# A change to a kernel

A Trainium2 kernel in Tile. Each change is traced through the code before it is run; then its result is given, and at the end why.

## The inputs

From the reference program:

~~~python
kernel_name = 'mk_conv_preact_d4_conv_nchw128_c5f77c'
~~~

The reference program's inputs, by name, type and shape:

~~~text
x: float32 [8, 128, 56, 56]
L0_conv_W_qkv: float32 [128, 384]
L0_conv_b_qkv: float32 [384]
L0_conv_lepe_w: float32 [128, 1, 3, 3]
L0_conv_lepe_b: float32 [128]
L0_conv_W_o: float32 [128, 128]
L0_conv_b_o: float32 [128]
L1_conv_gamma: float32 [128]
L1_conv_beta: float32 [128]
L1_conv_w_in: float32 [256, 128]
L1_conv_b_in: float32 [256]
L1_conv_w_ih: float32 [512, 256]
L1_conv_b_ih: float32 [512]
L1_conv_w_hh: float32 [512, 512]
L1_conv_b_hh: float32 [512]
L1_conv_w_out: float32 [128, 512]
L1_conv_b_out: float32 [128]
L2_conv_w3: float32 [128, 128, 3, 3]
L2_conv_w1: float32 [128, 128]
L2_conv_b: float32 [128, 128]
L3_conv_w1: float32 [128, 128, 3, 3]
L3_conv_w2: float32 [128, 128, 3, 3]
L3_conv_gamma1: float32 [128]
L3_conv_beta1: float32 [128]
L3_conv_mean1: float32 [128]
L3_conv_var1: float32 [128]
L3_conv_gamma2: float32 [128]
L3_conv_beta2: float32 [128]
L3_conv_mean2: float32 [128]
L3_conv_var2: float32 [128]
~~~

## The kernel

This version passes the check below. Parts that the changes do not touch are left out, as marked.

~~~python
import itertools
from contextlib import ExitStack
import numpy as np
import concourse.bass as bass
import concourse.tile as tile
from concourse import mybir
from concourse._compat import with_exitstack
F32 = mybir.dt.float32
I32 = mybir.dt.int32
U32 = mybir.dt.uint32
AF = mybir.ActivationFunctionType
ALU = mybir.AluOpType
AX = mybir.AxisListType
PSUM = bass.MemoryType.PSUM
P = 128
B = 8
HW = 56
NPX = HW * HW
NW = 7
WS = 8
NWIN = NW * NW
# ... lines 22 to 28 stand in the diff
KI, KH = RIN // P, RH // P
PW = HW + 2
EPS = 1e-5
NCH = 28
TC = NPX // NCH
WARM = 64
CL = P // 4
SEAM = 4e-6
@with_exitstack
def conv_stack_kernel(ctx: ExitStack, tc: tile.TileContext, a: dict, out: bass.AP):
    nc = tc.nc
    const = ctx.enter_context(tc.tile_pool(name="const", bufs=1))
    xpool = ctx.enter_context(tc.tile_pool(name="x", bufs=1))
    small = ctx.enter_context(tc.tile_pool(name="small", bufs=2))
# ... lines 43 to 58 stand in the diff
    nc.vector.memset(eps, EPS)
    def inv_std(var, n, name):
        sd = small.tile([P, n], F32, name=f"sd_{name}", tag=f"sd{n}")
        nc.scalar.activation(sd, var, AF.Sqrt, bias=eps)
        r = small.tile([P, n], F32, name=f"r_{name}", tag=f"r{n}")
        nc.vector.reciprocal(r, sd)
        return sd, r
    def channel_stats(b, mv, name):
        st = small.tile([P, NBLK, 6], F32, name=f"st_{name}", tag="st")
        for i in range(NBLK):
            nc.vector.bn_stats(st[:, i, :], X[:, b, i * BLK : (i + 1) * BLK])
        nc.vector.bn_aggr(mv, st.rearrange("p i s -> p (i s)"))
    def group_stats(mean, var, n, psum, tag, name):
        pm = psum.tile([P, n], F32, name=f"pm_{name}", tag=tag)
        nc.tensor.matmul(pm, gavg, mean, start=True, stop=True)
        gm = small.tile([P, n], F32, name=f"gm_{name}", tag=f"gm{n}")
        nc.vector.tensor_copy(gm, pm)
        d = small.tile([P, n], F32, name=f"d_{name}", tag=f"d{n}")
        nc.vector.tensor_sub(d, mean, gm)
        e = small.tile([P, n], F32, name=f"e_{name}", tag=f"e{n}")
        nc.vector.tensor_mul(e, d, d)
        nc.vector.tensor_add(e, e, var)
        pv = psum.tile([P, n], F32, name=f"pv_{name}", tag=tag)
        nc.tensor.matmul(pv, gavg, e, start=True, stop=True)
        return gm, d, pv
    def group_norm(b, psum, tag, name, mv=None):
        if mv is None:
            mv = small.tile([P, 2], F32, name=f"mv_{name}", tag="mv")
            channel_stats(b, mv, name)
        gm, _, pv = group_stats(mv[:, 0:1], mv[:, 1:2], 1, psum, tag, name)
        _, r = inv_std(pv, 1, name)
# ... lines 90 to 130 stand in the diff
        nc.scalar.dma_start(m1, a["m1"])
        w1 = const.tile([P, P], F32, name="w1")
        nc.scalar.dma_start(w1, a["w1_t"])
        bmat = const.tile([P, P], F32, name="bmat")
        nc.scalar.dma_start(bmat, a["L2_conv_b"])
        bsum = const.tile([P, 1], F32, name="bsum")
        nc.vector.tensor_reduce(bsum, bmat, AX.X, ALU.add)
        nc.vector.tensor_mul(w1, w1, m1)
        def vec3(name):
            t = const.tile([P, 1], F32, name=f"v3_{name}", tag=f"v3_{name}")
            nc.scalar.dma_start(t, a["L3_conv_" + name].rearrange("(p o) -> p o", o=1))
            return t
        bn = []
        for n in ("1", "2"):
            ga, be, me, va = (vec3(x + n) for x in ("gamma", "beta", "mean", "var"))
            _, s = inv_std(va, 1, f"l3_{n}")
            sc = const.tile([P, 1], F32, name=f"bns{n}", tag=f"bns{n}")
            nc.vector.tensor_mul(sc, s, ga)
            sh = const.tile([P, 1], F32, name=f"bnh{n}", tag=f"bnh{n}")
# ... lines 150 to 240 stand in the diff
        ps_1 = pre.enter_context(tc.tile_pool(name="ps_1", bufs=1, space=PSUM))
        win_t = c1.tile([P, RIN], F32, name="win_t")
        nc.sync.dma_start(win_t, a["w_in_t"])
        wih = c1.tile([P, KI, RH], F32, name="wih")
        nc.sync.dma_start(wih, a["w_ih_t"].rearrange("(k p) h -> p k h", p=P))
        whh = c1.tile([P, KH, RH], F32, name="whh")
        nc.sync.dma_start(whh, a["w_hh_t"].rearrange("(k p) h -> p k h", p=P))
        wout = c1.tile([P, KH, P], F32, name="wout")
        nc.sync.dma_start(wout, a["w_out_t"].rearrange("(k p) o -> p k o", p=P))
        def vec(name, n):
            t = c1.tile([P, n], F32, name=f"v_{name}", tag=f"v_{name}")
# ... lines 252 to 258 left out
        for m in range(KI):
            pb = ps_1.tile([P, 1], F32, name=f"pbeta_{m}", tag="pa")
            nc.tensor.matmul(pb, win_t[:, m * P : (m + 1) * P], beta, start=True, stop=True)
            nc.vector.tensor_add(bine[:, m : m + 1], pb, bin_[:, m : m + 1])
        mv = c1.tile([P, B, 2], F32, name="mv1")
        for b in range(B):
            channel_stats(b, mv[:, b, :], f"l1_{b}")
        mean = c1.tile([P, B], F32, name="mean1")
        nc.vector.tensor_copy(mean, mv[:, :, 0])
        var = c1.tile([P, B], F32, name="var1")
        nc.vector.tensor_copy(var, mv[:, :, 1])
        gm, d, pv = group_stats(mean, var, B, ps_1, "pa", "l1")
        sd, r = inv_std(pv, B, "l1")
# ... lines 272 to 274 left out
        nc.vector.tensor_reduce(mu, t, AX.X, ALU.add)
        nc.vector.tensor_scalar(mu, mu, 1.0 / B, None, ALU.mult)
        nc.vector.tensor_scalar(t, t, mu, None, ALU.subtract)
# ... lines 278 to 283 left out
        nc.vector.tensor_reduce(vb, vr, AX.X, ALU.add)
        nc.vector.tensor_scalar(vb, vb, 1.0 / B, None, ALU.mult)
        _, rb = inv_std(vb, 1, "l1b")
        nc.vector.tensor_mul(rb, rb, gamma)
        scl = c1.tile([P, B], F32, name="scl")
        nc.vector.tensor_scalar(scl, r, rb, None, ALU.mult)
        ctr = c1.tile([P, B], F32, name="ctr")
        nc.vector.scalar_tensor_tensor(ctr, sd, mu, gm, ALU.mult, ALU.add)
        pre.close()
        fast = ExitStack()
        row = fast.enter_context(tc.tile_pool(name="row", bufs=2))
        ps_r = fast.enter_context(tc.tile_pool(name="ps_r", bufs=2, space=PSUM))
        ps_a = fast.enter_context(tc.tile_pool(name="ps_a", bufs=2, space=PSUM))
        Xc = X.rearrange("p b (c t) -> p t c b", t=TC)
        seam = row.tile([P, KH, NCH - 1, B], F32, name="seam", bufs=1)
        kept = dram.tile([WARM, P, KH, NCH, B], F32, name="kept")
# ... lines 300 to 303 left out
        def prepare(s):
            src = Xc[:, pixel(s) : pixel(s) + 2, :, :]
            xn = row.tile([P, 2, NCH, B], F32, name=f"xn_{s}", tag="xn")
            for t in range(2):
                nc.gpsimd.tensor_tensor(
                    xn[:, t], src[:, t],
                    ctr.rearrange("p (o b) -> p o b", o=1).broadcast_to((P, NCH, B)), ALU.subtract,
                )
                nc.gpsimd.tensor_tensor(
                    xn[:, t], xn[:, t],
                    scl.rearrange("p (o b) -> p o b", o=1).broadcast_to((P, NCH, B)), ALU.mult,
                )
            inp = row.tile([P, KI, 2, NCH, B], F32, name=f"inp_{s}", tag="inp")
            for m in range(KI):
                pi = ps_a.tile([P, 2, NCH, B], F32, name=f"pi_{s}_{m}", tag="pi")
                nc.tensor.matmul(pi, win_t[:, m * P : (m + 1) * P], xn, start=True, stop=True)
                th = row.tile([P, 2, NCH, B], F32, name=f"th_{s}_{m}", tag="th")
                nc.scalar.activation(th, pi, AF.Tanh, bias=bine[:, m : m + 1])
                nc.vector.scalar_tensor_tensor(
                    inp[:, m], pi, bine[:, m : m + 1], th, ALU.add, ALU.subtract,
                )
            return inp
        def recall(s):
            g = row.tile([P, KH, NCH, B], F32, name=f"g_{s}", tag="g", bufs=4)
            nc.sync.dma_start(g, kept[known(s)])
            return g
        def step(s, x, prev, hs, between=None):
            ps = [ps_r.tile([P, 2, NCH, B], F32, name=f"ps_{s}_{f}", tag=f"ps{f}") for f in range(2)]
            fresh = known(s) is None
            def mm(f, ks, h):
                for i in range(2):
                    m = 2 * f + i
                    for k in ks:
# ... lines 337 to 346 left out
            if s < WARM:
                g = row.tile([P, KH, NCH, B], F32, name=f"gk_{s}", tag="gk", bufs=4)
                for m in range(KH):
                    nc.vector.tensor_scalar(g[:, m], ps[m // 2][:, m % 2], bg[:, m : m + 1], None, ALU.add)
# ... lines 351 to 354 left out
            for f in range(2):
                if prev:
                    mm(f, (2, 3), True)
                if fresh:
                    for i in range(2):
                        m = 2 * f + i
                        nc.scalar.activation(hs[f][:, s % 2, i], ps[f][:, i], AF.Tanh, bias=bg[:, m : m + 1])
                else:
                    v = row.tile([P, 2, NCH, B], F32, name=f"v_{s}_{f}", tag=f"v{f}")
                    nc.vector.tensor_tensor(v, ps[f], x[:, 2 * f : 2 * f + 2], ALU.add)
                    nc.scalar.activation(hs[f][:, s % 2], v, AF.Tanh)
        def outputs(s, hs):
            dst = Xc[:, pixel(s) : pixel(s) + 2, :, :]
            po = ps_a.tile([P, 2, NCH, B], F32, name=f"po_{s}", tag="po")
            def part(ks):
                for k in ks:
                    nc.tensor.matmul(po, wout[:, k, :], hs[k // 2][:, :, k % 2], start=(k == 0), stop=(k == KH - 1))
            def end():
                part((2, 3))
                for t in range(2):
                    nc.vector.scalar_tensor_tensor(dst[:, t], po[:, t], bout, dst[:, t], ALU.add, ALU.add)
            return [lambda: part((0, 1)), end]
        with tc.manual_schedule(engines={mybir.EngineType.PE}):
            END = WARM + TC
            x, prev, todo = prepare(0), None, []
            for s in range(0, END, 2):
                hs = [row.tile([P, 2, 2, NCH, B], F32, name=f"hs{f}_{s}", tag=f"hs{f}", bufs=3) for f in range(2)]
                for t in range(2):
                    if known(s) is not None:
                        x = recall(s + t)
                    if todo:
                        todo.pop(0)()
                    step(s + t, x, hs if t else prev, hs)
                    if t == 0 and s + 2 < END and known(s + 2) is None:
                        nxt = prepare(s + 2)
                x, prev = nxt, hs
                if s >= WARM:
                    todo = outputs(s, hs)
                if s + 2 == WARM:
                    first = [row.tile([P, 2, 2, NCH, B], F32, name=f"first{f}", tag=f"hs{f}", bufs=3) for f in range(2)]
# ... lines 395 to 406 left out
        held = c1.tile([P, 1], F32, name="held")
        nc.vector.tensor_reduce(held, seam.rearrange("p k c b -> p (k c b)"), AX.X, ALU.min)
# ... lines 409 to 411 left out
        nc.tensor.matmul(pn, held, ones, start=True, stop=True)
# ... lines 413 to 415 left out
        flag = nc.values_load(broken[0:1, 0:1], min_val=0, max_val=1,
                              skip_runtime_bounds_check_because="the result of a comparison")
# ... lines 418 to 421 left out
    with ExitStack() as l2:
        c2 = l2.enter_context(tc.tile_pool(name="c2", bufs=1))
        ps_g = l2.enter_context(tc.tile_pool(name="ps_g", bufs=2, space=PSUM))
# ... lines 425 to 432 left out
        def normed(b, pad, name, mv=None):
            gm, r = group_norm(b, ps_g, "pg", name, mv)
# ... lines 435 to 445 left out
        def spread(b):
            pad = pads2[b % 2]
            normed(b, pad, f"l2_{b}")
            flat = pad.rearrange("p u v -> p (u v)")
# ... lines 450 to 458 left out
        def layer2(b):
            pad = pads2[b % 2]
            rows = g3.rearrange("p r (u v) -> p r u v", v=PW)
            for i in range(NBLK):
                cols = slice(i * BLK, (i + 1) * BLK)
# ... lines 464 to 504 left out
        for i in range(2):
            e = c3.tile([P, WS, PW], F32, name=f"edge{i}", tag=f"edge{i}")
            nc.gpsimd.memset(e[:, :, 0:PW:PW - 1], 0.0)
            edges.append(e)
        def column_sums(v, rows, img):
            d = [img[:, :, k : k + 2 * H2 - 1 : 2] for k in range(4)]
            nc.gpsimd.tensor_tensor(v[:, 0, rows, :], d[0], d[2], ALU.subtract)
            nc.vector.tensor_tensor(v[:, 1, rows, :], d[1], d[2], ALU.add)
            nc.vector.tensor_tensor(v[:, 2, rows, :], d[2], d[1], ALU.subtract)
            nc.gpsimd.tensor_tensor(v[:, 3, rows, :], d[1], d[3], ALU.subtract)
        def conv3(u, v, i, name):
            pc = ps_w.tile([P, 4, 256], F32, name=name, tag="pw")
            m = [pc[:, k, : WS * H2].rearrange("p (y x) -> p y x", x=H2) for k in range(4)]
            for k in (1, 2, 0, 3):
                for dy in range(3):
                    nc.tensor.matmul(
                        m[k], u[:, dy, k, :], v[:, k, i * WS + dy : i * WS + dy + WS, :],
                        start=(dy == 0), stop=(dy == 2),
                    )
            c = blk.tile([P, WS, H2], F32, name=f"c_{name}", tag="c")
            nc.scalar.copy(c, m[1])
            t = blk.tile([P, 2, WS, H2], F32, name=f"t_{name}", tag="t")
            nc.vector.tensor_tensor(t[:, 0], c, m[2], ALU.add)
            nc.vector.tensor_tensor(t[:, 1], c, m[2], ALU.subtract)
            y = blk.tile([P, WS, H2, 2], F32, name=f"y_{name}", tag="yy")
            nc.vector.tensor_tensor(y[:, :, :, 0], t[:, 0], m[0], ALU.add)
            nc.vector.tensor_tensor(y[:, :, :, 1], t[:, 1], m[3], ALU.subtract)
            return y.rearrange("p y x o -> p y (x o)")
        def prepare(b):
            end = {}
            mv = small.tile([P, 2], F32, name=f"mv3_{b}", tag="mv")
            def norm():
                gm, r = normed(b, pad3, f"l3_{b}", mv)
                sh = small.tile([P, 1], F32, name=f"sh_{b}", tag="sh")
                nc.vector.tensor_mul(sh, gm, r)
                nc.vector.tensor_sub(sh, bn[1][1], sh)
                end.update(r=r, sh=sh)
            half = HW // 2
            sums = lambda y: column_sums(va, slice(1 + y, 1 + y + half), pad3[:, 1 + y : 1 + y + half, :])
            stats = lambda: channel_stats(b, mv, f"l3_{b}")
            return end, [stats, norm, lambda: sums(0), lambda: sums(half)]
        def layer3(b, end):
            then, steps = prepare(b + 1) if b + 1 < B else (None, [])
            for i in range(NBLK):
                y = conv3(ua, va, i, f"pc3a_{b}_{i}")
                mid = edges[(b * NBLK + i) % len(edges)]
                nc.scalar.activation(mid[:, :, 1 : 1 + HW], y, AF.Relu, bias=bn[0][1], scale=bn[0][0])
                column_sums(vb, slice(1 + i * WS, 1 + (i + 1) * WS), mid)
                if i == NBLK - 2 and steps:
                    steps.pop(0)()
            for i in range(NBLK):
                cols = slice(i * BLK, (i + 1) * BLK)
                y = conv3(ub, vb, i, f"pc3b_{b}_{i}")
                u = blk.tile([P, WS, HW], F32, name=f"u_{b}_{i}", tag="u")
                nc.scalar.activation(u, y, AF.Identity, bias=end["sh"], scale=bn[1][0])
                u = u.rearrange("p u v -> p (u v)")
                nc.vector.scalar_tensor_tensor(u, X[:, b, cols], end["r"], u, ALU.mult, ALU.add)
                y = blk.tile([P, BLK], F32, name=f"y_{b}_{i}", tag="y")
                nc.vector.scalar_tensor_tensor(y, u, 0.0, X[:, b, cols], ALU.max, ALU.add)
                nc.sync.dma_start(out[b][:, cols], y)
                if steps:
                    steps.pop(0)()
            return then
        end, steps = prepare(0)
        for step in steps:
# ... lines 570 to 572 left out
def sequential_rnn(tc, a, X, c1, win_t, wih, whh, wout, bine, bg, bout, ctr, scl):
    nc = tc.nc
    with ExitStack() as st:
        seq = st.enter_context(tc.tile_pool(name="seq", bufs=1))
        row = st.enter_context(tc.tile_pool(name="seqrow", bufs=2))
        ps_r = st.enter_context(tc.tile_pool(name="sps_r", bufs=1, space=PSUM))
        ps_h = st.enter_context(tc.tile_pool(name="sps_h", bufs=1, space=PSUM))
        ps_a = st.enter_context(tc.tile_pool(name="sps_a", bufs=2, space=PSUM))
        _sequential_rnn(tc, a, X, seq, row, ps_r, ps_h, ps_a, win_t, wih, whh, wout, bine, bg, bout, ctr, scl)
def _sequential_rnn(tc, a, X, c1, row, ps_r, ps_h, ps_a, win_t, wih, whh, wout, bine, bg, bout, ctr, scl):
    nc = tc.nc
    xg = [c1.tile([P, HW, KH, B], F32, name=f"xg{i}", tag=f"xg{i}") for i in range(2)]
    hs = [
        [c1.tile([P, HW, 2, 32], F32, name=f"hs{i}{f}", tag=f"hs{i}{f}") for f in range(2)]
# ... lines 587 to 592 left out
    RB = HW * B
    uid = itertools.count()
    def gate_inputs(off, dst):
        u = next(uid)
        state = {}
        def norm():
            xn = row.tile([P, HW, B], F32, name=f"xn_{u}", tag="xn")
            view = xn.rearrange("p t b -> p b t")
            nc.gpsimd.tensor_tensor(
                view, X[:, :, bass.ds(off, HW)],
                ctr.rearrange("p (b o) -> p b o", o=1).broadcast_to((P, B, HW)), ALU.subtract,
            )
            nc.gpsimd.tensor_tensor(
                xn, xn, scl.rearrange("p (o b) -> p o b", o=1).broadcast_to((P, HW, B)), ALU.mult
            )
            state["xn"] = xn.rearrange("p t b -> p (t b)")
            state["inp"] = row.tile([P, KI, RB], F32, name=f"inp_{u}", tag="inp")
        def shrink(m):
            pi = ps_a.tile([P, RB], F32, name=f"pi_{u}_{m}", tag="pa")
            nc.tensor.matmul(pi, win_t[:, m * P : (m + 1) * P], state["xn"], start=True, stop=True)
            th = row.tile([P, RB], F32, name=f"th_{u}_{m}", tag="th")
            nc.scalar.activation(th, pi, AF.Tanh, bias=bine[:, m : m + 1])
            nc.vector.scalar_tensor_tensor(
                state["inp"][:, m, :], pi, bine[:, m : m + 1], th, ALU.add, ALU.subtract
            )
        def gate_mm(m, k):
            if k == 0:
                state[m] = ps_a.tile([P, HW, B], F32, name=f"pg_{u}_{m}", tag="pa")
# ... lines 621 to 625 left out
            if k == KI - 1:
                nc.scalar.activation(dst[:, :, m, :], state[m], AF.Identity, bias=bg[:, m : m + 1])
        steps = [norm] + [lambda m=m: shrink(m) for m in range(KI)]
        steps += [lambda m=m, k=k: gate_mm(m, k) for m in range(KH) for k in range(KI)]
        return steps
    def outputs(off, h):
        u = next(uid)
        state = {}
        def mm(k):
            if k == 0:
                state["po"] = ps_a.tile([P, HW, B], F32, name=f"po_{u}", tag="pa")
            nc.tensor.matmul(state["po"], wout[:, k, :], h[k // 2][:, :, k % 2, :B], start=(k == 0), stop=(k == KH - 1))
            if k == KH - 1:
                xr = X[:, :, bass.ds(off, HW)]
                nc.vector.scalar_tensor_tensor(
                    xr, state["po"].rearrange("p t b -> p b t"), bout, xr, ALU.add, ALU.add
                )
        return [lambda k=k: mm(k) for k in range(KH)]
    def recur(i, between):
        u = next(uid)
        todo = list(between)
        every = HW / max(1, len(todo))
        for t in range(HW):
            src, at = (hs[i], t - 1) if t else (hs[1 - i], HW - 1)
            pa = [ps_r.tile([P, RH // 2], F32, name=f"pa_{u}_{t}_{f}", tag=f"pa{f}") for f in range(2)]
            for f in range(2):
                for k in range(KH):
                    nc.tensor.matmul(
                        pa[f][32 * k : 32 * k + 32, :], src[k // 2][:, at, k % 2, :],
                        whh[:, k, f * (RH // 2) : (f + 1) * (RH // 2)], start=True, stop=True,
                    )
            for f in range(2):
                part = row.tile([P, RH // 2], F32, name=f"part_{u}_{t}_{f}", tag=f"part{f}")
                nc.vector.tensor_copy(part, pa[f])
                ph = ps_h.tile([P, 2, B], F32, name=f"ph_{u}_{t}_{f}", tag=f"ph{f}")
                for m in range(2):
                    nc.tensor.matmul(ph[:, m, :], part[:, m * P : (m + 1) * P], hsum, start=True, stop=True)
                g = row.tile([P, 2, B], F32, name=f"g_{u}_{t}_{f}", tag=f"g{f}")
                nc.vector.tensor_add(g, ph, xg[i][:, t, 2 * f : 2 * f + 2, :])
                nc.scalar.activation(hs[i][f][:, t, :, :B], g, AF.Tanh)
            while todo and (len(between) - len(todo)) * every <= t:
                todo.pop(0)()
        for step in todo:
            step()
    def row_pair(off, last):
        recur(0, gate_inputs(off + HW, xg[1]))
        recur(1, outputs(off, hs[0]) + ([] if last else gate_inputs(off + 2 * HW, xg[0])))
        for step in outputs(off + HW, hs[1]):
            step()
    for step in gate_inputs(0, xg[0]):
        step()
    npair = HW // 2
# ... lines 678 to 744 stand in the diff
    ch = np.arange(P)
    one = np.float32
# ... lines 747 to 755 stand in the diff
        "w_out_t": g["L1_conv_w_out"].T[:, ORDER],
        "w3_c": np.stack([w3[r, :, :, :, r, :] for r in range(4)]).transpose(3, 1, 2, 0, 4).reshape(3 * CL, 3, 4, CL),
        "w1_t": g["L2_conv_w1"].T[ORDER][:, ORDER],
        "w1c_t": conv(g["L3_conv_w1"]),
# ... lines 760 to 767 stand in the diff
    for name in ("b_qkv", "lepe_b"):
        a["L0_conv_" + name] = g["L0_conv_" + name]
    a["L0_conv_W_qkv"] = g["L0_conv_W_qkv"][ORDER]
    a["L0_conv_W_o"] = g["L0_conv_W_o"][:, ORDER]
    a["L0_conv_b_o"] = g["L0_conv_b_o"][ORDER]
    for name in ("b_in", "b_ih", "b_hh"):
        a["L1_conv_" + name] = g["L1_conv_" + name]
    for name in ("gamma", "beta", "b_out"):
        a["L1_conv_" + name] = g["L1_conv_" + name][ORDER]
    a["L2_conv_b"] = g["L2_conv_b"][ORDER]
# ... lines 778 to 780 left out
    return {k: np.ascontiguousarray(v) for k, v in a.items()}
def kernel(**inputs):
# ... lines 783 to 786 left out
    for name, v in _layouts(inputs).items():
        arrays[f"in_{name}_dram"] = v
        aps[name] = nc.dram_tensor(f"in_{name}_dram", v.shape, mybir.dt.from_np(v.dtype), kind="ExternalInput").ap()
# ... lines 790 to 793 left out
    y = r.results[0]["out_0_dram"].reshape(B, P, HW, HW)
    return y[:, np.argsort(ORDER)]
~~~

## The check

Each version is built for the chip and then run in the instruction-level simulator with its race detector on. The run must end, and the outputs must be finite and agree with the reference within bounds. A version can fail by a data race, a semaphore race, a deadlock, NaN or inf, wrong values, a read of memory that it has not written, or a refusal by the build. The simulator fills memory that was never written with NaN and refuses most reads of bytes that still belong to an earlier tile. Tile gives a tile its slot at its first write; tiles of one tag take their slots in the order in which the code first writes them, while other ready work may be reordered; a deadlock over slots is found when the kernel is built.

## Change 1, to the kernel above

~~~diff
--- before.py
+++ after.py
@@ -22,7 +22,6 @@
 WPX = WS * WS
 BLK = NW * WPX
 NBLK = NPX // BLK
-HEADS = 8
 TOPK = 4
 QSCALE = 128.0 ** -0.5
 RIN, RH = 256, 512
@@ -43,16 +42,13 @@
     dram = ctx.enter_context(tc.tile_pool(name="dram", bufs=1, space=bass.MemoryType.DRAM))
     X = xpool.tile([P, B, NPX], F32, name="X")
     xkeep = dram.tile([B, P, NPX], F32, name="xkeep")
-    def load_const(name, shape):
-        t = const.tile(shape, F32, name=f"c_{name}", tag=f"c_{name}")
+    def load_const(name, shape, pool=None):
+        t = (pool or const).tile(shape, F32, name=f"c_{name}", tag=f"c_{name}")
         nc.scalar.dma_start(t, a[name])
         return t
     for b in range(2):
         nc.sync.dma_start(X[:, b, :], a["x"][b])
-    ident = load_const("ident", [P, P])
     gavg = load_const("gavg", [P, P])
-    hmask = load_const("hmask", [P, HEADS])
-    pmask = load_const("pmask", [P, 2])
     for b in range(2, B):
         nc.sync.dma_start(X[:, b, :], a["x"][b])
     eps = const.tile([P, 1], F32, name="eps")
@@ -90,41 +86,44 @@
         return gm, r
     with ExitStack() as l0:
         c0 = l0.enter_context(tc.tile_pool(name="c0", bufs=1))
-        samp = l0.enter_context(tc.tile_pool(name="samp", bufs=1))
+        samp = l0.enter_context(tc.tile_pool(name="samp", bufs=2))
         strip = l0.enter_context(tc.tile_pool(name="strip", bufs=2))
         win = l0.enter_context(tc.tile_pool(name="win", bufs=2))
         ps_s = l0.enter_context(tc.tile_pool(name="ps_s", bufs=2, space=PSUM))
         ps_t = l0.enter_context(tc.tile_pool(name="ps_t", bufs=1, space=PSUM))
         ps_o = l0.enter_context(tc.tile_pool(name="ps_o", bufs=1, space=PSUM))
         ps_p = l0.enter_context(tc.tile_pool(name="ps_p", bufs=1, space=PSUM))
+        ident = load_const("ident", [P, P], c0)
+        hmask = load_const("hmask", [P, 4], c0)
+        own = load_const("own", [P, P], c0)
         wqkv = c0.tile([P, 3 * P], F32, name="wqkv")
         nc.scalar.dma_start(wqkv, a["L0_conv_W_qkv"])
         wo = c0.tile([P, P], F32, name="wo")
         nc.scalar.dma_start(wo, a["L0_conv_W_o"])
-        lw = c0.tile([P, 9], F32, name="lw")
-        nc.scalar.dma_start(lw, a["lepe_w"])
         bqkv = c0.tile([P, 3], F32, name="bqkv")
         nc.scalar.dma_start(bqkv, a["L0_conv_b_qkv"].rearrange("(c p) -> p c", p=P))
         bv_row = c0.tile([P, P], F32, name="bv_row")
         nc.scalar.dma_start(
             bv_row, a["L0_conv_b_qkv"][2 * P : 3 * P].rearrange("(o c) -> o c", o=1).broadcast_to((P, P))
         )
+        wlep = c0.tile([3 * CL, 3, 4, CL], F32, name="wlep")
+        nc.scalar.dma_start(wlep, a["lepe_d"])
         lb = c0.tile([P, 1], F32, name="lb")
         nc.scalar.dma_start(lb, a["L0_conv_lepe_b"].rearrange("(p o) -> p o", o=1))
         bo = c0.tile([P, 1], F32, name="bo")
         nc.scalar.dma_start(bo, a["L0_conv_b_o"].rearrange("(p o) -> p o", o=1))
         bqs = c0.tile([P, 1], F32, name="bqs")
         nc.vector.tensor_scalar(bqs, bqkv[:, 0:1], QSCALE, None, ALU.mult)
-        wl = c0.tile([P, 9, P], F32, name="wl")
-        for t in range(9):
-            nc.vector.tensor_scalar(wl[:, t, :], wo, lw[:, t : t + 1], None, ALU.mult)
-        pb = ps_p.tile([P, 1], F32, name="pb", tag="pp")
-        nc.tensor.matmul(pb, wo, lb, start=True, stop=True)
-        obias = c0.tile([P, 1], F32, name="obias")
-        nc.vector.tensor_add(obias, pb, bo)
-        vimg = c0.tile([P, PW, PW], F32, name="vimg")
-        nc.gpsimd.memset(vimg[:, 0:PW:PW - 1, :], 0.0)
-        nc.gpsimd.memset(vimg[:, :, 0:PW:PW - 1], 0.0)
+        vimg = [dram.tile([P, PW, PW], F32, name=f"vimg{i}", tag=f"vimg{i}") for i in range(2)]
+        vpix = [dram.tile([NWIN + 1, WPX, P], F32, name=f"vpix{i}", tag=f"vpix{i}") for i in range(2)]
+        zero = c0.tile([P, 2, PW], F32, name="zero")
+        nc.gpsimd.memset(zero, 0.0)
+        vrow = []
+        for i in range(2):
+            nc.sync.dma_start(vimg[i][:, 0:PW:PW - 1, :], zero)
+            t = c0.tile([P, WS, PW], F32, name=f"vrow{i}", tag=f"vrow{i}")
+            nc.gpsimd.memset(t[:, :, 0:PW:PW - 1], 0.0)
+            vrow.append(t)
         w3 = const.tile([3 * CL, 3, 4, CL], F32, name="w3")
         nc.scalar.dma_start(w3, a["w3_c"])
         m1 = const.tile([P, P], F32, name="m1")
@@ -150,91 +149,260 @@
             nc.vector.tensor_mul(sh, me, sc)
             nc.vector.tensor_sub(sh, be, sh)
             bn.append((sc, sh))
-        for b in range(B):
-            gm, r = group_norm(b, ps_p, "pp", f"l0_{b}")
-            xw = samp.tile([P, NWIN, WPX], F32, name=f"xw_{b}", tag="xw")
-            for i in range(NW):
+        qs, ks, selrs, lepes, os_ = {}, {}, {}, {}, {}
+        def preparation(b):
+            st = {}
+            xw = samp.tile([P, NWIN, WPX], F32, name=f"xw_{b}", tag="xw", bufs=1)
+            xwf = xw.rearrange("p w x -> p (w x)")
+            xm = samp.tile([P, NWIN], F32, name=f"xm_{b}", tag="xm", bufs=1)
+            kT = samp.tile([P, NWIN, WPX], F32, name=f"kT_{b}", tag="kT")
+            mv = small.tile([P, 2], F32, name=f"mv0_{b}", tag="mv0")
+            st.update(xw=xw)
+            ks[b] = kT
+            def stats():
+                channel_stats(b, mv, f"l0_{b}")
+            def norm():
+                st["gm"], st["r"] = group_norm(b, ps_p, "pp", f"l0_{b}", mv)
+            def keys(i):
+                wins, cols = slice(i * NW, (i + 1) * NW), slice(i * BLK, (i + 1) * BLK)
                 nc.vector.tensor_scalar(
-                    xw[:, i * NW : (i + 1) * NW, :].rearrange("p j (u v) -> p j u v", v=WS),
-                    X[:, b, i * BLK : (i + 1) * BLK].rearrange("p (u j v) -> p j u v", u=WS, v=WS),
-                    gm, r, ALU.subtract, ALU.mult,
-                )
-            xwf = xw.rearrange("p w x -> p (w x)")
-            xm = win.tile([P, NWIN], F32, name=f"xm_{b}", tag="xm", bufs=1)
-            nc.vector.tensor_reduce(xm, xw, AX.X, ALU.add)
-            qk_win = []
-            for s, (mul, bias) in enumerate(((QSCALE / WPX, bqs), (1.0 / WPX, bqkv[:, 1:2]))):
-                pw = ps_p.tile([P, NWIN], F32, name=f"pw_{b}_{s}", tag="pp")
-                nc.tensor.matmul(pw, wqkv[:, s * P : (s + 1) * P], xm, start=True, stop=True)
-                t = win.tile([P, NWIN], F32, name=f"qkw_{b}_{s}", tag=f"qkw{s}", bufs=1)
-                nc.vector.tensor_scalar(t, pw, mul, bias, ALU.mult, ALU.add)
-                qk_win.append(t)
-            pl = ps_p.tile([NWIN, NWIN], F32, name=f"pl_{b}", tag="pp")
-            nc.tensor.matmul(pl, qk_win[0], qk_win[1], start=True, stop=True)
-            logit = win.tile([NWIN, NWIN], F32, name=f"logit_{b}", tag="logit", bufs=1)
-            nc.vector.tensor_copy(logit, pl)
-            top = win.tile([NWIN, 8], F32, name=f"top_{b}", tag="top", bufs=1)
-            nc.vector.max(top, logit)
-            topi = win.tile([NWIN, 8], U32, name=f"topi_{b}", tag="topi", bufs=1)
-            nc.vector.max_index(topi, top, logit)
-            sel = win.tile([NWIN, TOPK], I32, name=f"sel_{b}", tag="sel", bufs=1)
-            nc.vector.tensor_scalar(sel, topi[:, :TOPK], float(NWIN - 1), None, ALU.min)
-            selr = win.tile([1, NWIN * TOPK], I32, name=f"selr_{b}", tag="selr")
-            nc.sync.dma_start(selr, sel)
-            kT = samp.tile([P, NWIN, WPX], F32, name=f"kT_{b}", tag="kT")
-            kTf = kT.rearrange("p w x -> p (w x)")
-            vpx = samp.tile([P, NWIN, P], F32, name=f"vpx_{b}", tag="vpx")
-            for i in range(NW):
-                cols = slice(i * BLK, (i + 1) * BLK)
-                pk = ps_s.tile([P, BLK], F32, name=f"pk_{b}_{i}", tag="ps_s")
+                    xw[:, wins, :].rearrange("p j (u v) -> p j u v", v=WS),
+                    X[:, b, cols].rearrange("p (u j v) -> p j u v", u=WS, v=WS),
+                    st["gm"], st["r"], ALU.subtract, ALU.mult,
+                )
+                pk = ps_p.tile([P, BLK], F32, name=f"pk_{b}_{i}", tag="pp")
                 nc.tensor.matmul(pk, wqkv[:, P : 2 * P], xwf[:, cols], start=True, stop=True)
-                nc.vector.tensor_scalar(kTf[:, cols], pk, bqkv[:, 1:2], None, ALU.add)
-                pv = ps_s.tile([P, BLK], F32, name=f"pvt_{b}_{i}", tag="ps_s")
-                nc.tensor.matmul(pv, wqkv[:, 2 * P :], xwf[:, cols], start=True, stop=True)
+                nc.vector.tensor_scalar(
+                    kT[:, wins, :].rearrange("p w x -> p (w x)"), pk, bqkv[:, 1:2], None, ALU.add
+                )
+            def image(i):
+                pv = ps_p.tile([P, BLK], F32, name=f"pvt_{b}_{i}", tag="pp")
+                nc.tensor.matmul(
+                    pv, wqkv[:, 2 * P :], xwf[:, i * BLK : (i + 1) * BLK], start=True, stop=True
+                )
+                t = vrow[i % 2]
                 nc.scalar.activation(
-                    vimg[:, 1 + i * WS : 1 + (i + 1) * WS, 1 : 1 + HW].rearrange(
-                        "p u (j v) -> p j u v", v=WS
-                    ),
+                    t[:, :, 1 : 1 + HW].rearrange("p u (j v) -> p j u v", v=WS),
                     pv.rearrange("p (j u v) -> p j u v", u=WS, v=WS),
                     AF.Identity, bias=bqkv[:, 2:3],
                 )
-            for w0 in range(0, NWIN, 4):
-                n = min(4, NWIN - w0)
-                pv = ps_s.tile([P, 4, P], F32, name=f"pvp_{b}_{w0}", tag="ps_s")
-                for w in range(w0, w0 + n):
-                    for h in (0, WPX):
-                        nc.tensor.matmul(
-                            pv[h : h + WPX, w - w0, :], xw[:, w, :], wqkv[:, 2 * P :],
-                            start=True, stop=True,
-                        )
-                nc.vector.tensor_tensor(
-                    vpx[:, w0 : w0 + n, :], pv[:, :n, :],
-                    bv_row.rearrange("p (o c) -> p o c", o=1).broadcast_to((P, n, P)), ALU.add,
-                )
+                nc.sync.dma_start(vimg[b % 2][:, 1 + i * WS : 1 + (i + 1) * WS, :], t)
+            def pixels(n):
+                w0, m = 8 * n, min(8, NWIN - 8 * n)
+                pv = ps_p.tile([P, 4, P], F32, name=f"pvp_{b}_{n}", tag="pp")
+                for w in range(m):
+                    h = (w % 2) * WPX
+                    nc.tensor.matmul(
+                        pv[h : h + WPX, w // 2, :], xw[:, w0 + w, :], wqkv[:, 2 * P :], start=True, stop=True
+                    )
+                t = strip.tile([P, 4, P], F32, name=f"vp_{b}_{n}", tag="vp")
+                if m == 8:
+                    nc.vector.tensor_tensor(
+                        t, pv, bv_row.rearrange("p (o c) -> p o c", o=1).broadcast_to((P, 4, P)), ALU.add
+                    )
+                    nc.sync.dma_start(
+                        vpix[b % 2][w0 : w0 + 8].rearrange("(n h) x c -> (h x) n c", h=2), t
+                    )
+                else:
+                    nc.vector.tensor_tensor(t[:WPX, 0, :], pv[:WPX, 0, :], bv_row[:WPX, :], ALU.add)
+                    nc.sync.dma_start(vpix[b % 2][w0], t[:WPX, 0, :])
+            def means():
+                nc.vector.tensor_reduce(xm, xw, AX.X, ALU.add)
+                st["qk"] = []
+                for s, (mul, bias) in enumerate(((QSCALE / WPX, bqs), (1.0 / WPX, bqkv[:, 1:2]))):
+                    pw = ps_p.tile([P, NWIN], F32, name=f"pw_{b}_{s}", tag="pp")
+                    nc.tensor.matmul(pw, wqkv[:, s * P : (s + 1) * P], xm, start=True, stop=True)
+                    t = samp.tile([P, NWIN], F32, name=f"qkw_{b}_{s}", tag=f"qkw{s}", bufs=1)
+                    nc.vector.tensor_scalar(t, pw, mul, bias, ALU.mult, ALU.add)
+                    st["qk"].append(t)
+            def route():
+                pl = ps_p.tile([NWIN, NWIN], F32, name=f"pl_{b}", tag="pp")
+                nc.tensor.matmul(pl, st["qk"][0], st["qk"][1], start=True, stop=True)
+                logit = samp.tile([NWIN, NWIN], F32, name=f"logit_{b}", tag="logit", bufs=1)
+                nc.vector.tensor_copy(logit, pl)
+                top = samp.tile([NWIN, 8], F32, name=f"top_{b}", tag="top", bufs=1)
+                nc.vector.max(top, logit)
+                topi = samp.tile([NWIN, 8], U32, name=f"topi_{b}", tag="topi", bufs=1)
+                nc.vector.max_index(topi, top, logit)
+                sel = samp.tile([NWIN, TOPK], I32, name=f"sel_{b}", tag="sel", bufs=1)
+                nc.vector.tensor_scalar(sel, topi[:, :TOPK], float(NWIN - 1), None, ALU.min)
+                selrs[b] = samp.tile([1, NWIN * TOPK], I32, name=f"selr_{b}", tag="selr")
+                nc.sync.dma_start(selrs[b], sel)
+            steps = {3: stats, 8: norm, 44: means, 45: route}
             for i in range(NW):
-                cols = slice(i * BLK, (i + 1) * BLK)
-                pq = ps_p.tile([P, BLK], F32, name=f"pq_{b}_{i}", tag="pp")
-                nc.tensor.matmul(pq, wqkv[:, :P], xwf[:, cols], start=True, stop=True)
-                q = strip.tile([P, NW, WPX], F32, name=f"q_{b}_{i}", tag="q")
-                nc.vector.tensor_scalar(
-                    q.rearrange("p j x -> p (j x)"), pq, bqkv[:, 0:1], QSCALE, ALU.add, ALU.mult
-                )
-                o = strip.tile([P, WS, HW], F32, name=f"o_{b}_{i}", tag="o")
-                for j in range(NW):
-                    window(nc, win, ps_s, ps_t, ps_o, ident, hmask, pmask, selr, kT, vpx, q, o, b, i, j)
-                py = ps_p.tile([P, WS, HW], F32, name=f"py_{b}_{i}", tag="pp")
-                for t in range(9):
+                steps[10 + 5 * i] = lambda i=i: keys(i)
+                steps[11 + 5 * i] = lambda i=i: image(i)
+                if i:
+                    steps[12 + 5 * i] = lambda i=i: pixels(i - 1)
+            steps[43] = lambda: pixels(NW - 1)
+            return xwf, steps
+        def queries(b, i, xwf):
+            pq = ps_p.tile([P, BLK], F32, name=f"pq_{b}_{i}", tag="pp")
+            nc.tensor.matmul(pq, wqkv[:, :P], xwf[:, i * BLK : (i + 1) * BLK], start=True, stop=True)
+            q = strip.tile([P, NW, WPX], F32, name=f"q_{b}_{i}", tag="q")
+            nc.vector.tensor_scalar(
+                q.rearrange("p j x -> p (j x)"), pq, bqkv[:, 0:1], QSCALE, ALU.add, ALU.mult
+            )
+            qs[b, i] = q
+        def neighbours(b, i):
+            t = strip.tile([3 * CL, 4, (WS + 2) * PW], F32, name=f"v3_{b}_{i}", tag="v3", bufs=1)
+            flat = vimg[b % 2].rearrange("(g c) u v -> c g (u v)", c=CL)
+            for k in range(3):
+                n = (WS + 2) * PW - k
+                nc.sync.dma_start(
+                    t[k * CL : (k + 1) * CL, :, :n], flat[:, :, i * WS * PW + k : i * WS * PW + k + n]
+                )
+            return t
+        def depthwise(b, i, v3):
+            rows = v3.rearrange("p g (u v) -> p g u v", v=PW)
+            pl = ps_p.tile([P, WS, HW], F32, name=f"plep_{b}_{i}", tag="pp")
+            for dy in range(3):
+                for g in range(4):
                     nc.tensor.matmul(
-                        py, wl[:, t, :],
-                        vimg[:, i * WS + t // 3 : i * WS + t // 3 + WS, t % 3 : t % 3 + HW],
-                        start=(t == 0), stop=False,
+                        pl[g * CL : (g + 1) * CL], wlep[:, dy, g, :], rows[:, g, dy : dy + WS, :HW],
+                        start=(dy == 0), stop=(dy == 2),
                     )
-                nc.tensor.matmul(py, wo, o, start=False, stop=True)
-                nc.vector.scalar_tensor_tensor(
-                    X[:, b, cols], py.rearrange("p u v -> p (u v)"), obias, X[:, b, cols],
-                    ALU.add, ALU.add,
-                )
-            nc.sync.dma_start(xkeep[b], X[:, b, :])
+            t = strip.tile([P, WS, HW], F32, name=f"lep_{b}_{i}", tag="lep")
+            nc.scalar.activation(t, pl, AF.Identity, bias=lb)
+            lepes[b, i] = t
+        def project(b, i):
+            o, cols = os_.pop((b, i)), slice(i * BLK, (i + 1) * BLK)
+            t = lepes.pop((b, i))
+            nc.gpsimd.tensor_add(t, t, o[:, 0])
+            nc.gpsimd.tensor_add(t, t, o[:, 1])
+            py = ps_p.tile([P, BLK], F32, name=f"py_{b}_{i}", tag="pp")
+            nc.tensor.matmul(py, wo, t.rearrange("p u v -> p (u v)"), start=True, stop=True)
+            nc.vector.scalar_tensor_tensor(X[:, b, cols], py, bo, X[:, b, cols], ALU.add, ALU.add)
+            if i == NW - 1:
+                nc.sync.dma_start(xkeep[b], X[:, b, :])
+        wins = {}
+        def gather(W):
+            b, w = divmod(W, NWIN)
+            i, j = divmod(w, NW)
+            _, idx = nc.values_load_multi_w_load_instructions(
+                selrs[b][0:1, w * TOPK : (w + 1) * TOPK],
+                engines=[mybir.EngineType.Pool, mybir.EngineType.SP],
+                min_val=0, max_val=NWIN - 1,
+                skip_runtime_bounds_check_because="indices of maxima over 49 values, clamped to 48",
+            )
+            kw = win.tile([P, TOPK, WPX], F32, name=f"ks_{W}", tag="ks", bufs=3)
+            vw = win.tile([P, 2, P], F32, name=f"vs_{W}", tag="vs", bufs=4)
+            for t in range(TOPK):
+                nc.gpsimd.tensor_copy(kw[:, t : t + 1, :], ks[b][:, bass.ds(idx[t], 1), :])
+                h = (t % 2) * WPX
+                nc.sync.dma_start(
+                    vw[h : h + WPX, t // 2, :],
+                    vpix[b % 2][bass.ds(idx[t], 1)].rearrange("o x c -> (o x) c"),
+                )
+            qm = win.tile([P, 4, WPX], F32, name=f"qm_{W}", tag="qm")
+            nc.gpsimd.tensor_tensor(
+                qm, qs[b, i][:, j : j + 1, :].broadcast_to((P, 4, WPX)),
+                hmask.rearrange("p (h o) -> p h o", o=1).broadcast_to((P, 4, WPX)), ALU.mult,
+            )
+            wins[W] = dict(kw=kw.rearrange("p t x -> p (t x)"), vw=vw, qm=qm)
+        def scores(W):
+            s_ = wins[W]
+            s = ps_s.tile([P, 4, TOPK * WPX], F32, name=f"s_{W}", tag="s")
+            for g in (0, 2, 1, 3):
+                h = slice((g // 2) * 64, (g // 2 + 1) * 64)
+                nc.tensor.matmul(
+                    s[:, g, :], s_["qm"][h, 2 * (g % 2) : 2 * (g % 2) + 2, :], s_["kw"][h], start=True, stop=True
+                )
+            nmax = win.tile([P, 4], F32, name=f"nmax_{W}", tag="nmax")
+            nc.vector.tensor_reduce(nmax, s, AX.X, ALU.max, negate=True)
+            e = win.tile([P, 4, TOPK * WPX], F32, name=f"e_{W}", tag="e")
+            den = win.tile([P, 4], F32, name=f"den_{W}", tag="den")
+            for g in range(4):
+                nc.scalar.activation(
+                    e[:, g, :], s[:, g, :], AF.Exp, bias=nmax[:, g : g + 1], accum_out=den[:, g : g + 1]
+                )
+            rden = win.tile([P, 4], F32, name=f"rden_{W}", tag="rden")
+            nc.vector.reciprocal(rden, den)
+            r = win.tile([P, 4, CL], F32, name=f"rc_{W}", tag="rc")
+            nc.gpsimd.tensor_tensor(
+                r, rden.rearrange("p (g o) -> p g o", o=1).broadcast_to((P, 4, CL)),
+                own.rearrange("p (g c) -> p g c", c=CL), ALU.mult,
+            )
+            s_.update(e=e, r=r)
+        def turn(W):
+            s_ = wins[W]
+            s_["eT"] = []
+            for c in range(2):
+                pt = ps_t.tile([P, 4, P], F32, name=f"pt_{W}_{c}", tag=f"pt{c}")
+                for g in range(4):
+                    nc.tensor.transpose(pt[:, g, :], s_["e"][:, g, c * P : (c + 1) * P], ident)
+                t = win.tile([P, 4, P], F32, name=f"eT_{W}_{c}", tag=f"eT{c}")
+                if c == 0:
+                    nc.vector.tensor_copy(t, pt)
+                else:
+                    nc.scalar.copy(t, pt)
+                s_["eT"].append(t)
+        def values(W):
+            b, w = divmod(W, NWIN)
+            i, j = divmod(w, NW)
+            s_ = wins.pop(W)
+            po = ps_o.tile([P, 2, 2, WPX], F32, name=f"po_{W}", tag="po")
+            nc.tensor.transpose(
+                po[:, 1].rearrange("p h x -> p (h x)"), s_["r"].rearrange("p g c -> p (g c)"), ident
+            )
+            for g in range(4):
+                ch = slice(g * CL, (g + 1) * CL)
+                for c in range(2):
+                    nc.tensor.matmul(
+                        po[ch, 0].rearrange("p h x -> p (h x)"), s_["vw"][:, c, ch], s_["eT"][c][:, g, :],
+                        start=(c == 0), stop=(c == 1),
+                    )
+            d = win.tile([P, 2, WPX], F32, name=f"d_{W}", tag="d")
+            nc.scalar.copy(d, po[:, 1])
+            if j == 0:
+                os_[b, i] = strip.tile([P, 2, WS, HW], F32, name=f"o_{b}_{i}", tag="o")
+            nc.vector.tensor_tensor(
+                os_[b, i][:, :, :, j * WS : (j + 1) * WS],
+                po[:, 0].rearrange("p h (u v) -> p h u v", v=WS),
+                d.rearrange("p h (u v) -> p h u v", v=WS), ALU.mult,
+            )
+        with tc.manual_schedule(engines={mybir.EngineType.PE}):
+            xwf, steps = preparation(0)
+            for at in sorted(steps):
+                steps[at]()
+            queries(0, 0, xwf)
+            v3 = neighbours(0, 0)
+            for W in range(2):
+                gather(W)
+            scores(0)
+            END = B * NWIN
+            nxt, steps = None, {}
+            for W in range(END + 1):
+                b, w = divmod(W, NWIN)
+                i, j = divmod(w, NW)
+                if w == 0 and b < B:
+                    xwf = nxt or xwf
+                    nxt, steps = preparation(b + 1) if b + 1 < B else (None, {})
+                if W + 2 < END:
+                    gather(W + 2)
+                if W + 1 < END:
+                    scores(W + 1)
+                if j == 2 and b < B:
+                    depthwise(b, i, v3)
+                    following = (b, i + 1) if i + 1 < NW else (b + 1, 0)
+                    if following[0] < B and following[1]:
+                        v3 = neighbours(*following)
+                if j == 4 and b < B:
+                    if i + 1 < NW:
+                        queries(b, i + 1, xwf)
+                    elif b + 1 < B:
+                        queries(b + 1, 0, nxt)
+                if W:
+                    values(W - 1)
+                if W < END:
+                    turn(W)
+                if j == 1 and W > 1:
+                    project(*divmod(W // NW - 1, NW))
+                if w in steps:
+                    steps[w]()
+                if w == NWIN - 2 and b + 1 < B:
+                    v3 = neighbours(b + 1, 0)
+            project(B - 1, NW - 1)
     with ExitStack() as l1:
         c1 = l1.enter_context(tc.tile_pool(name="c1", bufs=1))
         pre = ExitStack()
@@ -678,67 +846,6 @@
     with tc.For_i(0, npair - 1, 1) as i:
         row_pair(i * (2 * HW), False)
     row_pair((npair - 1) * 2 * HW, True)
-def window(nc, win, ps_s, ps_t, ps_o, ident, hmask, pmask, selr, kT, vpx, q, o, b, i, j):
-    w = i * NW + j
-    nm = f"{b}_{w}"
-    _, idx = nc.values_load_multi_w_load_instructions(
-        selr[0:1, w * TOPK : (w + 1) * TOPK], engines=[mybir.EngineType.Pool],
-        min_val=0, max_val=NWIN - 1,
-        skip_runtime_bounds_check_because="indices of maxima over 49 values, clamped to 48",
-    )
-    ks = win.tile([P, TOPK, WPX], F32, name=f"ks_{nm}", tag="ks")
-    vs = win.tile([P, 2, P], F32, name=f"vs_{nm}", tag="vs")
-    for t in range(TOPK):
-        nc.gpsimd.tensor_copy(ks[:, t : t + 1, :], kT[:, bass.ds(idx[t], 1), :])
-    for t in range(TOPK):
-        half = slice((t % 2) * WPX, (t % 2 + 1) * WPX)
-        nc.gpsimd.tensor_copy(vs[half, t // 2 : t // 2 + 1, :], vpx[half, bass.ds(idx[t], 1), :])
-    ksf = ks.rearrange("p t x -> p (t x)")
-    qm = win.tile([P, HEADS, WPX], F32, name=f"qm_{nm}", tag="qm")
-    nc.gpsimd.tensor_tensor(
-        qm, q[:, j : j + 1, :].broadcast_to((P, HEADS, WPX)),
-        hmask.rearrange("p (h o) -> p h o", o=1).broadcast_to((P, HEADS, WPX)), ALU.mult,
-    )
-    s = ps_s.tile([P, 4, TOPK * WPX], F32, name=f"s_{nm}", tag="ps_s")
-    for g in range(4):
-        nc.tensor.matmul(s[:, g, :], qm[:, 2 * g : 2 * g + 2, :], ksf, start=True, stop=True)
-    nmax = win.tile([P, 4], F32, name=f"nmax_{nm}", tag="nmax")
-    nc.vector.tensor_reduce(nmax, s, AX.X, ALU.max, negate=True)
-    e = win.tile([P, 4, TOPK * WPX], F32, name=f"e_{nm}", tag="e")
-    den = win.tile([P, 4], F32, name=f"den_{nm}", tag="den")
-    for g in range(4):
-        nc.scalar.activation(
-            e[:, g, :], s[:, g, :], AF.Exp, bias=nmax[:, g : g + 1], accum_out=den[:, g : g + 1]
-        )
-    rden = win.tile([P, 4], F32, name=f"rden_{nm}", tag="rden")
-    nc.vector.reciprocal(rden, den)
-    for g in range(4):
-        nc.vector.tensor_scalar(e[:, g, :], e[:, g, :], rden[:, g : g + 1], None, ALU.mult)
-    eT = []
-    for c in range(2):
-        pt = ps_t.tile([P, 4, P], F32, name=f"pt_{nm}_{c}", tag=f"pt{c}")
-        for g in range(4):
-            nc.tensor.transpose(pt[:, g, :], e[:, g, c * P : (c + 1) * P], ident)
-        t = win.tile([P, 4, P], F32, name=f"eT_{nm}_{c}", tag=f"eT{c}")
-        if c == 0:
-            nc.vector.tensor_copy(t, pt)
-        else:
-            nc.scalar.copy(t, pt)
-        eT.append(t)
-    po = ps_o.tile([P, 2, WPX], F32, name=f"po_{nm}", tag="po")
-    for g in range(4):
-        ch = slice(32 * g, 32 * g + 32)
-        for c in range(2):
-            nc.tensor.matmul(
-                po[ch].rearrange("p h x -> p (h x)"), vs[:, c, ch], eT[c][:, g, :],
-                start=(c == 0), stop=(c == 1),
-            )
-    oh = win.tile([P, WPX], F32, name=f"oh_{nm}", tag="oh")
-    nc.vector.tensor_scalar(oh, po[:, 0, :], pmask[:, 0:1], None, ALU.mult)
-    nc.vector.scalar_tensor_tensor(
-        o[:, :, j * WS : (j + 1) * WS], po[:, 1, :].rearrange("p (u v) -> p u v", v=WS), pmask[:, 1:2],
-        oh.rearrange("p (u v) -> p u v", v=WS), ALU.mult, ALU.add,
-    )
 ORDER = np.arange(P).reshape(CL, 4).T.reshape(P)
 def _layouts(inputs):
     g = {k: np.asarray(v) for k, v in inputs.items()}
@@ -747,9 +854,13 @@
     same = ORDER[:, None] % 4 == ORDER[None, :] % 4
     conv = lambda w: w[ORDER][:, ORDER].transpose(1, 2, 3, 0).reshape(P, 9, P)
     w3 = conv(g["L2_conv_w3"]).reshape(4, CL, 3, 3, 4, CL)
+    lepe = np.zeros((3, CL, 3, 4, CL), one)
+    lepe[:, np.arange(CL), :, :, np.arange(CL)] = (
+        g["L0_conv_lepe_w"].reshape(4, CL, 3, 3).transpose(1, 3, 2, 0)
+    )
     a = {
         "x": g["x"][:, ORDER].reshape(B, P, NPX),
-        "lepe_w": g["L0_conv_lepe_w"].reshape(P, 9),
+        "lepe_d": lepe.reshape(3 * CL, 3, 4, CL),
         "w_in_t": g["L1_conv_w_in"].T[ORDER],
         "w_ih_t": g["L1_conv_w_ih"].T,
         "w_hh_t": g["L1_conv_w_hh"].T,
@@ -760,8 +871,8 @@
         "w2c_t": conv(g["L3_conv_w2"]),
         "ident": np.eye(P, dtype=one),
         "gavg": (ORDER[:, None] // 4 == ORDER[None, :] // 4).astype(one) / one(4),
-        "hmask": (ch[:, None] // 16 == np.arange(HEADS)[None, :]).astype(one),
-        "pmask": (ch[:, None] // 16 % 2 == np.arange(2)[None, :]).astype(one),
+        "hmask": (ch[:, None] // 16 % 4 == np.arange(4)[None, :]).astype(one),
+        "own": (ch[:, None] // 64 == ch[None, :] // 16 % 2).astype(one),
         "hsum": (ch[:, None] % 32 == np.arange(B)[None, :]).astype(one),
         "m1": (~same).astype(one),
     }
~~~

### Trace

1. Hunks in order.
   - HEADS goes; `load_const` takes a pool; `ident`, `hmask` (now [P,4]) and the new `own` move to `c0`, and `pmask` goes.
   - `samp` gets bufs=2. `lw`, `wl`, `obias` and the SBUF `vimg` go. `wlep`, DRAM `vimg`/`vpix` pairs, `zero` and `vrow` arrive.
   - The sample loop becomes `preparation(b)` steps plus a window pipeline under manual PE order. Tags: `xw` (bufs=1), `kT` (2), `pp` (one bank), `s`, `po`, `v3`, `vp`, `lep`, `o` and others.
   - `window` is deleted. Layouts gain `lepe_d`, `own` and a new `hmask`.

2. PSUM banks. `s` [P,4,256] fp32 is 4096 B, two banks, with two buffers: 4. `pt0` and `pt1` take 2, `po` 1 and `pp` 1. The total is 8 of 8.

3. Could the half-row matmuls in `scores` collide? g=0,1 read partitions 0-63 and write bank 0 of the tile; g=2,3 read 64-127 and write bank 1. The Trainium skill's PSUM page warns of different row tiles writing one bank at once; here each row tile has its own bank, so the order (0,2,1,3) is clean.

4. Head masks. For g, half g//2 and mask columns 2*(g%2) and +1 give heads 2g and 2g+1, since `ch // 16 % 4` counts heads inside a half. `own` keeps rden on query half p//64 only for channels with ch//16%2 equal to it, so the half o[:,0]+o[:,1] picks each channel's own head. Values agree with the removed `pmask` code.

5. `po`: the transpose writes columns 128-255, then each g runs start at c=0 and accumulates at c=1 on its own quadrant. Clearing bits leaves the transposed data alone, as the PSUM page of the Trainium skill says. `depthwise` interleaves four groups in one bank, but each on its own 32-partition quadrant, so their zero regions are separate.

6. `neighbours` bounds: for k=2, n = 580-2 = 578 and the matmul's last element is 9*58+55 = 577, inside. For i=6 the source ends at 2784+580 = 3364 = 58*58. The vimg top and bottom rows come from `zero`; side columns come from the `vrow` memsets. No unwritten byte is read. `lepe` is indexed [dx,c,dy,g,c] and assigned from (c,dx,dy,g), with the separated index axes moved to the front, so the shapes match.

7. `pixels(i - 1)` runs after `keys(i)`: it needs windows up to 8i-1, and 7i+6 is written, enough for i up to 6. The tail n=6 has m=1, window 48, at step 43 after keys(6) at step 40. The `(h x)` DRAM view has stride 8192 = 64*128 for h, so it merges.

8. Gathers ahead. `gather(W + 2)` at w=47 needs selrs[b+1] (step 45) and qs[b+1,0] (w=46, j==4): both are issued earlier. `rc` with two buffers: rc_{W+1} waits for the transpose in values(W-1), a later PE instruction. Does the PE need rc_{W+1} before that? Between them stand only `depthwise` and `queries`, which read neither rc nor that window's Pool output, so that wait resolves. `vw` has 4 buffers, `ks` 3 and `qm` 2; gather(W+2) reuses the slots of W-2, W-1 and W, whose readers were issued in earlier iterations.

9. Lifetime of `xw`. It is declared with `tag="xw", bufs=1`, so xw_0 and xw_1 share one slot. Who reads xw_0, and until when? The prologue runs all steps of sample 0 and `queries(0, 0, xwf)`. In the loop `if j == 4 and b < B` calls `queries(b, i + 1, xwf)`, at W = 4, 11, 18, 25, 32 and 39 for rows 1 to 6. At W=0 `xwf = nxt or xwf` leaves xwf as xw_0's view, since nxt is None. So the last read of xw_0 is the `pq` matmul at W=39.

10. Who first writes xw_1? At W=0 `nxt, steps = preparation(1)` only declares it. `if w in steps: steps[w]()` fires stats at W=3, norm at W=8 and `keys(0)` at W=10, whose `nc.vector.tensor_scalar(xw[:, wins, :]...` is the first write. There xw_1 must take the slot, and that requires every accessor of xw_0 to finish, including the `pq` matmuls of W=11, 18, 25, 32 and 39.

11. Can the PE reach those matmuls first? `keys(0)` also issues `nc.tensor.matmul(pk, wqkv[:, P : 2 * P], xwf[:, cols], ...)`, reading xw_1. The block is under `tc.manual_schedule(engines={mybir.EngineType.PE})`, so PE order is code order: pk_1_0 at W=10 precedes pq_0_2 at W=11. pk_1_0 waits for the xw_1 write, that waits for xw_0's release, and that waits for pq_0_2, queued behind pk_1_0. This is a cycle.

12. Would any reordering break it? The single `pp` bank gives a second edge: pk_1_0 comes before pq_0_2 in tag order too, so pq_0_2 cannot take the bank before pk_1_0 has been written and read. Two buffers on the pool default do not help, because `xw` overrides with bufs=1. `kT`, also written at W=10 while sample 0 still gathers from it, has two buffers and is not part of the cycle.

13. Space: the removed `vpx` (25088 B), `vimg` (13456 B) and `wl` (4608 B) roughly offset the second `kT` (12544 B), `v3` (9280 B), `vp`, `lep`, the larger `o` and the `vrow` tiles. No growth that matters.

14. Weighing: layouts, masks, banks and bounds all hold. The `xw` slot cycle is independent of timing and appears at sample 0, window 10, with the slot wait found while the kernel is built. No race or wrong value can be reached before it. The forecast is a deadlock over the single `xw` slot.

Verdict before the run: it deadlocks (chance of passing: 4 in 100).

### Result

The version deadlocked.

~~~text
DeadlockException: Deadlock detected!
Tile mv0_4_11280 (needed by I-11579, InstBNStatsAggregate from kernel.py::66) is waiting for a slot of tag 'mv0' of pool 'small' (bufs=2); all of that tag's slots are held by mv0_2_4040, mv0_3_7660.
Tile xw_1_436 (needed by I-1226, InstTensorScalarPtr from kernel.py::168) is waiting for a slot of tag 'xw' of pool 'samp' (bufs=1); all of that tag's slots are held by xw_0_185.
Tile st_l0_6_18811 (needed by I-18812, InstBNStats from kernel.py::65) is waiting for a slot of tag 'st' of pool 'small' (bufs=2); all of that tag's slots are held by st_l0_4_11571, st_l0_5_15191.
Tile vs_14_1315 (needed by I-1317, InstDMACopy from kernel.py::293) is waiting for a slot of tag 'vs' of pool 'win' (bufs=4); all of that tag's slots are held by vs_10_999, vs_11_1086, vs_12_1171, vs_13_1241.
Tile ks_15_1380 (needed by I-1382, InstTensorCopy from kernel.py::291) is waiting for a slot of tag 'ks' of pool 'win' (bufs=3); all of that tag's slots are held by ks_12_1170, ks_13_1240, ks_14_1314.
Tile v3_0_3_1632 (needed by I-1633, InstDMACopy from kernel.py::252) is waiting for a slot of tag 'v3' of pool 'strip' (bufs=1); all of that tag's slots are held by v3_0_2_1129.
If the tiles on a line above must be live at the same time, raise bufs= for their tag or give some of them another tag.
  line 902, in kernel: with tile.TileContext(nc) as tc:
~~~

## Trying a fix

Steps 9 to 12 found it: xw_1_436, needed by I-1226 at kernel.py::168, waits for xw_0_185 in `samp`. The other lines follow from that stall. The repair must end xw_0's life before the window loop; a second 12544 B `xw` hardly fits, while X still holds later rows unprojected.

~~~diff
--- before.py
+++ after.py
@@ -236,8 +236,14 @@
                     steps[12 + 5 * i] = lambda i=i: pixels(i - 1)
             steps[43] = lambda: pixels(NW - 1)
-            return xwf, steps
-        def queries(b, i, xwf):
+            return st, steps
+        def queries(b, i, st):
+            xq = strip.tile([P, NW, WPX], F32, name=f"xq_{b}_{i}", tag="vp")
+            nc.vector.tensor_scalar(
+                xq.rearrange("p j (u v) -> p j u v", v=WS),
+                X[:, b, i * BLK : (i + 1) * BLK].rearrange("p (u j v) -> p j u v", u=WS, v=WS),
+                st["gm"], st["r"], ALU.subtract, ALU.mult,
+            )
             pq = ps_p.tile([P, BLK], F32, name=f"pq_{b}_{i}", tag="pp")
-            nc.tensor.matmul(pq, wqkv[:, :P], xwf[:, i * BLK : (i + 1) * BLK], start=True, stop=True)
+            nc.tensor.matmul(pq, wqkv[:, :P], xq.rearrange("p j x -> p (j x)"), start=True, stop=True)
             q = strip.tile([P, NW, WPX], F32, name=f"q_{b}_{i}", tag="q")
             nc.vector.tensor_scalar(
@@ -363,8 +369,8 @@
             )
         with tc.manual_schedule(engines={mybir.EngineType.PE}):
-            xwf, steps = preparation(0)
+            cur, steps = preparation(0)
             for at in sorted(steps):
                 steps[at]()
-            queries(0, 0, xwf)
+            queries(0, 0, cur)
             v3 = neighbours(0, 0)
             for W in range(2):
@@ -377,5 +383,5 @@
                 i, j = divmod(w, NW)
                 if w == 0 and b < B:
-                    xwf = nxt or xwf
+                    cur = nxt or cur
                     nxt, steps = preparation(b + 1) if b + 1 < B else (None, {})
                 if W + 2 < END:
@@ -390,5 +396,5 @@
                 if j == 4 and b < B:
                     if i + 1 < NW:
-                        queries(b, i + 1, xwf)
+                        queries(b, i + 1, cur)
                     elif b + 1 < B:
                         queries(b + 1, 0, nxt)
~~~

Each query row is normalised again from X before its projection, so xw_b is last read in its own preparation, before keys(0) of b+1. The 1792 B xq fits the 2048 B `vp` slot and adds no SBUF. Mean and r now live until w=39; sample b+2 takes those two-buffer slots later. The remaining tags free their slots in code order or without a PE cycle. The near-full SBUF and whatever the deadlock hid are the remaining risk. Chance of passing: 77 in 100.

The patched version passed the check.

The passing run confirms that the `xw` cycle is gone, and the check found no further fault behind it; the version was not run on a chip. "The repair must end xw_0's life before the window loop" is too strict: reads ahead of `keys(0)` at W=10 are safe. The patch cures the fault for the check. It gives up the reuse of `xw` by `queries`, adding one VectorE instruction per row and sharing the `vp` slots with `pixels`.

## Why change 1 failed

A slot passes to the next tile of its tag only when every accessor of the old tile is done, which is Tile's rule, and `manual_schedule` keeps the PE in code order. So no PE read of the old tile may stand behind PE work that needs the new one. Before the change, each pass of `for b in range(B)` issued all reads of `xw` before the next sample's first write.

On a chip. The build stops while the instructions are being ordered, so no program exists and nothing reaches a chip.

The trace in hindsight. The forecast was right, by the real cause. Steps 9 to 11 decided it, and they hold. Recounted and holding: 4+2+1+1 banks, 577 inside 578, 3364 = 58*58, 25088, 13456 and 4608 bytes, 12544 and 9280 bytes, and the `vs`, `ks` and `qm` reuse distances. The patched version keeps the mask, bank and bounds lines and passed. No second fault showed, and none of the deciding steps rested on left-out lines.

To carry over. When work of the next sample is interleaved into the current one under a fixed PE order, compare, for each tag, the position of a tile's first write and of the work that needs it with the last access of the tiles that then hold that tag's `bufs` slots. If a read of the old tile stands in the fixed order behind work that needs the new one, and no other slot of the tag can come free, the build finds a cycle, even where the slices alone would be safe: here `keys(i)` of the next sample comes at w = 10 + 5i, after row i was read at w = 7i - 3 (row 0 before the loop).
